# A change to a kernel

A Trainium2 kernel in Tile. Each change is traced through the code before it is run; then its result is given, and at the end why.

## The reference

~~~python
import numpy as np
import jax
import jax.numpy as jnp
def _softmax(x, axis=-1):
    return jax.nn.softmax(x, axis=axis)
def _gelu(x):
    return jax.nn.gelu(x, approximate=True)
def _silu(x):
    return jax.nn.silu(x)
def _sigmoid(x):
    return jax.nn.sigmoid(x)
def _layernorm(x, axis=-1, eps=1e-5):
    m = jnp.mean(x, axis=axis, keepdims=True)
    v = jnp.var(x, axis=axis, keepdims=True)
    return (x - m) / jnp.sqrt(v + eps)
def _scatter_add(tgt, idx, src, axis=0):
    return tgt.at[idx].add(src)
def _segment_sum(src, seg, n):
    return jax.ops.segment_sum(src, seg, n)
kernel_name = 'mk_conv_preact_d2_conv_nchw384_d61436'
def setup_inputs(seed: int = 0):
    np.random.seed(seed)
    _w = jnp.asarray
    def _rec_inputs():
        import jax
        import jax.numpy as jnp
        _gk = jax.random.key(seed)
        x = -0.0003483 + 1 * jax.random.normal(jax.random.fold_in(_gk, 1), (1, 384, 192, 192), jnp.float32)
        return x
    x = _rec_inputs()
    def _L0_conv_setup():
        import jax, jax.numpy as jnp
        import numpy as np
        from jax import lax
        DIM = 384
        HEADS = 8
        DS = 2
        def _topk_softmax(attn, kk):
            idx = lax.top_k(attn, kk)[1]
            mask = jax.nn.one_hot(idx, attn.shape[-1], dtype=attn.dtype).sum(-2)
            return jax.nn.softmax(jnp.where(mask > 0, attn, -jnp.inf), axis=-1)
        key = jax.random.key(seed)
        ks = jax.random.split(key, 6)
        d = DIM
        x = jax.random.normal(ks[0], (1, d, 192, 192), jnp.float32)
        w_qkv = jax.random.normal(ks[1], (3 * d, d), jnp.float32) * 0.02
        b_qkv = jnp.zeros((3 * d,), jnp.float32)
        w_dw = jax.random.normal(ks[2], (3 * d, 1, 3, 3), jnp.float32) * 0.1
        b_dw = jnp.zeros((3 * d,), jnp.float32)
        w_proj = jax.random.normal(ks[3], (d, d), jnp.float32) * 0.02
        b_proj = jnp.zeros((d,), jnp.float32)
        temperature = jnp.ones((HEADS, 1, 1), jnp.float32)
        a1 = jnp.array([0.2], jnp.float32)
        a2 = jnp.array([0.2], jnp.float32)
        a3 = jnp.array([0.2], jnp.float32)
        a4 = jnp.array([0.2], jnp.float32)
        return {'x': x, 'w_qkv': w_qkv, 'b_qkv': b_qkv, 'w_dw': w_dw, 'b_dw': b_dw, 'w_proj': w_proj, 'b_proj': b_proj, 'temperature': temperature, 'a1': a1, 'a2': a2, 'a3': a3, 'a4': a4}
    _L0_conv_all = _L0_conv_setup()
    _L0_conv_in = {k: v for k, v in _L0_conv_all.items() if k in ('w_qkv', 'b_qkv', 'w_dw', 'b_dw', 'w_proj', 'b_proj', 'temperature', 'a1', 'a2', 'a3', 'a4', )}
    del _L0_conv_all
    def _L1_conv_setup():
        import jax, jax.numpy as jnp
        import numpy as np
        STRIDE = 1
        PAD = 3
        def _dwconv(x, w, stride, pad):
            C = x.shape[1]
            return jax.lax.conv_general_dilated(x, w, window_strides=(stride, stride), padding=[(pad, pad), (pad, pad)], dimension_numbers=('NCHW', 'OIHW', 'NCHW'), feature_group_count=C)
        key = jax.random.key(seed)
        k1, k2 = jax.random.split(key)
        x = jax.random.normal(k1, (16, 384, 64, 64), dtype=jnp.float32)
        k_sz = 7
        fan_out = 1 * k_sz * k_sz
        std = np.sqrt(2.0 / fan_out).astype(np.float32)
        weight = jax.random.normal(k2, (384, 1, k_sz, k_sz), dtype=jnp.float32) * std
        return {'x': x, 'weight': weight}
    _L1_conv_all = _L1_conv_setup()
    _L1_conv_in = {k: v for k, v in _L1_conv_all.items() if k in ('weight', )}
    del _L1_conv_all
    return {
        "x": x,
        "L0_conv_w_qkv": _L0_conv_in["w_qkv"],
        "L0_conv_b_qkv": _L0_conv_in["b_qkv"],
        "L0_conv_w_dw": _L0_conv_in["w_dw"],
        "L0_conv_b_dw": _L0_conv_in["b_dw"],
        "L0_conv_w_proj": _L0_conv_in["w_proj"],
        "L0_conv_b_proj": _L0_conv_in["b_proj"],
        "L0_conv_temperature": _L0_conv_in["temperature"],
        "L0_conv_a1": _L0_conv_in["a1"],
        "L0_conv_a2": _L0_conv_in["a2"],
        "L0_conv_a3": _L0_conv_in["a3"],
        "L0_conv_a4": _L0_conv_in["a4"],
        "L1_conv_weight": _L1_conv_in["weight"],
    }
def reference(x, L0_conv_w_qkv, L0_conv_b_qkv, L0_conv_w_dw, L0_conv_b_dw, L0_conv_w_proj, L0_conv_b_proj, L0_conv_temperature, L0_conv_a1, L0_conv_a2, L0_conv_a3, L0_conv_a4, L1_conv_weight):
    import jax
    import jax.numpy as jnp
    def _L0_conv_ref(x, w_qkv, b_qkv, w_dw, b_dw, w_proj, b_proj, temperature, a1, a2, a3, a4):
        import jax, jax.numpy as jnp
        import numpy as np
        from jax import lax
        DIM = 384
        HEADS = 8
        DS = 2
        def _topk_softmax(attn, kk):
            idx = lax.top_k(attn, kk)[1]
            mask = jax.nn.one_hot(idx, attn.shape[-1], dtype=attn.dtype).sum(-2)
            return jax.nn.softmax(jnp.where(mask > 0, attn, -jnp.inf), axis=-1)
        b, c, h, w = x.shape
        qkv = jnp.einsum('bchw,oc->bohw', x, w_qkv) + b_qkv[None, :, None, None]
        hs, ws = (h // DS, w // DS)
        qkv = qkv.reshape(b, 3 * c, hs, DS, ws, DS).max(axis=(3, 5))
        qkv = lax.conv_general_dilated(qkv, w_dw, (1, 1), 'SAME', feature_group_count=3 * c, dimension_numbers=('NCHW', 'OIHW', 'NCHW'))
        qkv = qkv + b_dw[None, :, None, None]
        q, k, v = jnp.split(qkv, 3, axis=1)
        hw = hs * ws
        C = c // HEADS
        q = q.reshape(b, HEADS, C, hw)
        k = k.reshape(b, HEADS, C, hw)
        v = v.reshape(b, HEADS, C, hw)
        q = q / jnp.clip(jnp.linalg.norm(q, axis=-1, keepdims=True), 1e-12)
        k = k / jnp.clip(jnp.linalg.norm(k, axis=-1, keepdims=True), 1e-12)
        attn = jnp.einsum('bhcn,bhdn->bhcd', q, k) * temperature[None]
        out = _topk_softmax(attn, C // 2) @ v * a1 + _topk_softmax(attn, C * 2 // 3) @ v * a2 + _topk_softmax(attn, C * 3 // 4) @ v * a3 + _topk_softmax(attn, C * 4 // 5) @ v * a4
        out = out.reshape(b, c, hs, ws)
        out = jax.nn.gelu(out, approximate=False)
        out = jnp.repeat(jnp.repeat(out, DS, axis=2), DS, axis=3)
        out = jnp.einsum('bchw,oc->bohw', out, w_proj) + b_proj[None, :, None, None]
        return out
    def _L1_conv_ref(x, weight):
        import jax, jax.numpy as jnp
        import numpy as np
        STRIDE = 1
        PAD = 3
        def _dwconv(x, w, stride, pad):
            C = x.shape[1]
            return jax.lax.conv_general_dilated(x, w, window_strides=(stride, stride), padding=[(pad, pad), (pad, pad)], dimension_numbers=('NCHW', 'OIHW', 'NCHW'), feature_group_count=C)
        w_sym = (weight + jnp.rot90(weight, k=1, axes=(2, 3)) + jnp.rot90(weight, k=2, axes=(2, 3)) + jnp.rot90(weight, k=3, axes=(2, 3))) * 0.25
        return _dwconv(x, w_sym, STRIDE, PAD)
    def _gn(v, G=32, eps=1e-5):
        B_, C_, H_, W_ = v.shape
        g = v.reshape(B_, G, C_ // G, H_, W_)
        m = jnp.mean(g, axis=(2, 3, 4), keepdims=True)
        s = jnp.var(g, axis=(2, 3, 4), keepdims=True)
        return ((g - m) / jnp.sqrt(s + eps)).reshape(v.shape)
    def _ln_c(v, eps=1e-6):
        m = jnp.mean(v, axis=1, keepdims=True)
        s = jnp.var(v, axis=1, keepdims=True)
        return (v - m) / jnp.sqrt(s + eps)
    def _ln_t(v, eps=1e-5):
        m = jnp.mean(v, axis=-1, keepdims=True)
        s = jnp.var(v, axis=-1, keepdims=True)
        return (v - m) / jnp.sqrt(s + eps)
    def _to_tokens(v):
        B_, C_, H_, W_ = v.shape
        return v.reshape(B_, C_, H_ * W_).transpose(0, 2, 1)
    def _from_tokens(t, like):
        B_, C_, H_, W_ = like.shape
        return t.transpose(0, 2, 1).reshape(B_, C_, H_, W_)
    x = x + _L0_conv_ref(_gn(x), L0_conv_w_qkv, L0_conv_b_qkv, L0_conv_w_dw, L0_conv_b_dw, L0_conv_w_proj, L0_conv_b_proj, L0_conv_temperature, L0_conv_a1, L0_conv_a2, L0_conv_a3, L0_conv_a4)
    x = x + _L1_conv_ref(_gn(x), L1_conv_weight)
    return x
~~~

## The kernel

This version passes the check below. Parts that the changes do not touch are left out, as marked.

~~~python
from contextlib import ExitStack
import concourse.bass as bass
import concourse.tile as tile
from concourse import mybir
from concourse.masks import make_identity
from concourse._compat import with_exitstack
F32 = mybir.dt.float32
AF = mybir.ActivationFunctionType
ALU = mybir.AluOpType
AX = mybir.AxisListType
P = 128
C = 384
KT = C // P
O3 = 3 * C
CT = O3 // P
HW = 192
PS = HW // 2
HEADS = 8
HC = C // HEADS
KKS = (HC // 2, HC * 2 // 3, HC * 3 // 4, HC * 4 // 5)
GROUPS = 32
GC = C // GROUPS
PR = 4
NB = PS // PR
# ... lines 25 to 32 left out
MEET = [
    [
        dt
        for dt in range(KT)
        if any(
            (TURN + ct * P + j) % C // HC in range(dt * P // HC, ((dt + 1) * P - 1) // HC + 1)
# ... lines 39 to 49 left out
KS = 7
TR = 32
NT = HW // TR
ED = 8
# ... lines 54 to 77 stand in the diff
@with_exitstack
def conv_preact_d2(
    ctx: ExitStack,
    tc: tile.TileContext,
    x: bass.AP,
    wqkvT: bass.AP,
    bqkv: bass.AP,
    wdw: bass.AP,
    bdw: bass.AP,
    wprojT: bass.AP,
    bproj: bass.AP,
    temp: bass.AP,
    a1: bass.AP,
    a2: bass.AP,
    a3: bass.AP,
    a4: bass.AP,
    w7: bass.AP,
    out: bass.AP,
):
    nc = tc.nc
    PSUM = bass.MemoryType.PSUM
    xv = x.rearrange("(t p) n -> p t n", p=P)
    const = ctx.enter_context(tc.tile_pool(name="const", bufs=1))
# ... lines 101 to 106 stand in the diff
    nc.vector.memset(ones, 1.0)
    halfneg = const.tile([P, KT], F32, name="halfneg")
    nc.vector.memset(halfneg, -0.5)
    halfpos = const.tile([P, 2 * KT], F32, name="halfpos")
    nc.vector.memset(halfpos, 0.5)
    gsel = const.tile([P, KT, C], F32, name="gsel")
    nc.gpsimd.memset(gsel, 1.0)
    for kt in range(KT):
        g = gsel[:, kt, :].rearrange("p (g j) -> p g j", j=GC)
        nc.gpsimd.affine_select(
            out=g, in_=g, compare_op=ALU.is_ge, fill=0.0, base=kt * P,
            pattern=[[-GC, GROUPS], [0, GC]], channel_multiplier=1,
        )
        nc.gpsimd.affine_select(
            out=g, in_=g, compare_op=ALU.is_ge, fill=0.0, base=GC - 1 - kt * P,
            pattern=[[GC, GROUPS], [0, GC]], channel_multiplier=-1,
        )
    hsel = const.tile([HEADS, C], F32, name="hsel")
    nc.gpsimd.memset(hsel, 1.0)
    hv = hsel.rearrange("p (g j) -> p g j", j=HC)
    nc.gpsimd.affine_select(
        out=hv, in_=hv, compare_op=ALU.is_equal, fill=0.0, base=0,
# ... lines 129 to 151 left out
    w7s = const.tile([P, KT, KS, KS], F32, name="w7s")
# ... lines 153 to 175 left out
        for kt in range(KT):
# ... lines 177 to 192 left out
    def along_free(dst, src, pool, name, tag=None, pin=lambda ins: ins):
# ... lines 194 to 204 left out
    ROW = (NT + 2) * (PS + 2)
    def row_tiles(pool, name, n):
        t = pool.tile([P, n * KT * ROW], F32, name=name)
        rows = [
# ... lines 209 to 212 left out
    vrows, rowbuf = row_tiles(rowp, "rows", 3)
# ... lines 214 to 243 left out
    spots = [rowbuf[:, k * 512 : (k + 1) * 512] for k in range(3 * KT * ROW // 512)]
# ... lines 245 to 252 left out
    keep = tc.keep_in_program_order
    with tc.tile_pool(name="stp", bufs=1) as stp, tc.tile_pool(name="xsp", bufs=5) as xsp:
# ... lines 255 to 314 left out
        mids = stp.tile([P, KT + 1], F32, name="mids0")
# ... lines 316 to 353 left out
        for kt in range(TWO):
            normed(kt, total(f"gs0_{kt}", 2, terms[kt]), mids[:, kt : kt + 1])
        for kt in range(TWO):
# ... lines 357 to 359 left out
        for lo, hi in ((0, 2 * C), (2 * C, O3)):
            for kt in range(TWO):
                nc.scalar.mul(wq[:, kt, lo:hi], wq[:, kt, lo:hi], rstd0[:, kt : kt + 1])
        def begin(i):
            b, ct, g = begun_qk[i]
            ps = next(large)
            rows = held[b].rearrange("p t (r c) -> p t r c", c=HW)
# ... lines 367 to 380 left out
        kt = TWO
        mid = mids[:, kt : kt + 1]
# ... lines 383 to 404 left out
        stats0, settled = normed(kt, ps, mid)
# ... lines 406 to 426 left out
    with tc.issue_after(loaded):
        whole = (C - TURN) // P
# ... lines 429 to 431 left out
        over = C - TURN - whole * P
        nc.sync.dma_start(wp[0:over, whole], wprojT[C - over :])
        nc.sync.dma_start(wp[over:P, whole], wprojT[0:TURN])
    sumd = const.tile([P, CT], F32, name="sumd")
    with tc.issue_after(settled):
        nc.vector.tensor_reduce(sumd, wd, AX.X, ALU.add)
    negb = const.tile([P, CT], F32, name="negb")
    bdb = const.tile([P, CT], F32, name="bdb")
    def fill(dst, ct, *shape):
# ... lines 441 to 443 left out
        src = ones[:, 0:n]
        if len(shape) == 2:
            src = src.rearrange("p (a b) -> p a b", b=shape[1])
        nc.scalar.mul(dst, src, negb[:, ct : ct + 1])
    def row_borders(tiles):
        for ct, t in enumerate(tiles):
# ... lines 450 to 456 stand in the diff
    def image_rows(ct, b, t0, nt):
        return bass.AP(
            x.tensor,
            x.offset + (ct * P * HW + t0 * TR + b * RB) * HW,
            [[HW * HW, P], [TR * HW, nt], [1, RB * HW]],
        )
    def convolve(i, t0, ct, xb, pin):
        b, rows = order[i], place(i)
        o = (2 * KT + ct) * P
        ps = pv.tile([P, UT, 512], F32, name=f"pv{b}_{t0}_{ct}", tag="pv")
        for u in range(UT):
            for kt in range(KT):
                pin(
                    nc.tensor.matmul(
                        ps[:, u, 0 : RB * HW], wq[:, kt, o : o + P], xb[:, u, kt, :],
# ... lines 472 to 474 left out
        pin(
            nc.vector.tensor_reduce(
                rows[ct][:, 1 + t0 : 1 + t0 + UT, 1 : PS + 1],
                ps[:, :, 0 : RB * HW].rearrange("p u (a w b) -> p u w a b", a=2, b=2),
                AX.XY,
# ... lines 480 to 483 left out
    def depthwise_v(i, ct, dys, pin=lambda ins: ins):
        b = order[i % NBC]
        if (i, ct) not in vbs:
            tag = f"vlast{i}" if i >= NBC - 1 else "vb"
            vbs[i, ct] = vp.tile(
                [P, NT, PS], F32, name=f"vb{i}_{ct}", tag=tag, bufs=KT if i >= NBC - 1 else 2 * KT
            )
        dst = vbs[i, ct]
        for dy in dys:
            r = b + dy - 1
            t0 = 1 + r // NBC
            rows = place(i + dy - 1)[ct]
            for j in range(3):
                src = rows[:, t0 : t0 + NT, j : j + PS]
                w = wd[:, 2 * KT + ct, 3 * dy + j : 3 * dy + j + 1]
                if (i, ct) in begun:
                    pin(nc.vector.scalar_tensor_tensor(dst, src, w, dst, ALU.mult, ALU.add))
                else:
                    begun.add((i, ct))
                    pin(
                        nc.vector.tensor_scalar(
                            dst, src, w, bdb[:, 2 * KT + ct : 2 * KT + ct + 1], ALU.mult, ALU.add
                        )
                    )
    with ExitStack() as bx:
        padp = bx.enter_context(tc.tile_pool(name="padp", bufs=1))
        qkp = bx.enter_context(tc.tile_pool(name="qkp", bufs=5))
# ... lines 511 to 516 stand in the diff
                keep(
                    nc.gpsimd.tensor_copy(
                        bass.AP(
                            g.tensor,
                            g.offset + (GP + ED - 1) * ED,
                            [g.ap[0], [ED, KS], [GP * ED, KS], [GP * ED + 1, ED]],
                        ),
                        w7s[:, kt].unsqueeze(3).to_broadcast([P, KS, KS, ED]),
# ... lines 525 to 527 left out
                cs = slice(kt * P, (kt + 1) * P)
                for i in range(1, WIN - 1):
                    f = row_of(i)
                    for k in range(2):
                        keep(nc.gpsimd.dma_start(
                            wt[k, f : f + ED, cs].rearrange("f c n -> c f n"),
                            bass.AP(
                                g.tensor,
                                g.offset + (k * GP * ED + i - 1) * ED,
                                [g.ap[0], [GP * ED, ED], [1, ED * ED]],
                            ),
                        ))
                    if i % 2 == 0:
                        yield
# ... lines 542 to 549 stand in the diff
                        )
        rings = [
# ... lines 552 to 555 left out
        def pinned(ins):
            keep(ins)
            while ins.ins.engine == mybir.EngineType.PE and between and next(between[0], between) is between:
                between.pop(0)
            return ins
        def pooled(b, ct, xb, taps):
            rows = xb.rearrange("p t (r c) -> p t r c", c=HW)
            t = ring[ct]
            r0 = 1 + b % 3 * PR
            for g in range(3):
                begun, there = sums_qk.pop((b, ct, g), (None, False))
                ps = begun
                if not there:
                    ps = next(large)
                    if begun is not None:
                        nc.scalar.copy(ps, begun)
# ... lines 572 to 601 left out
        def bordered(b, ct):
            t = ring[ct]
            row = slice(1, PS + 1)
# ... lines 605 to 610 left out
        def depthwise(b, ct, dst, pin):
            r0 = b % 3 * PR
            acc = sum_bank(b)[:, 0:C].rearrange("p (r c) -> p r c", c=PS)
            for tap in range(9):
                i, j = divmod(tap, 3)
                src = ring[ct][:, r0 + i : r0 + i + PR, j : j + PS]
# ... lines 617 to 692 left out
        def transposed(b, ct, dst):
# ... lines 694 to 700 left out
            flat = dst.rearrange("p h w -> p (h w)")
# ... lines 702 to 706 left out
            waiting.append(squared(b, ct, flat))
# ... lines 708 to 714 left out
        def unit(b, ct, tap):
# ... lines 716 to 718 left out
            dst = begun_dw[b, ct]
            flat = dst.rearrange("p h w -> p (h w)")
            r0 = b % 3 * PR
            i, j = divmod(tap, 3)
            src = ring[ct][:, r0 + i : r0 + i + PR, j : j + PS]
# ... lines 724 to 730 left out
            else:
                part = parts[turn_of_part % len(parts)]
# ... lines 733 to 749 left out
        def summed_up():
            for b in range(1, NB):
                for ct in (1, 2, 3, 5):
                    dst = begun_dw.pop((b, ct))
                    r0 = b % 3 * PR
                    acc = sum_bank(b)[:, 0:C].rearrange("p (r c) -> p r c", c=PS)
                    before = dst
                    for tap in range(AHEAD_TAPS[ct], 9):
                        i, j = divmod(tap, 3)
                        src = ring[ct][:, r0 + i : r0 + i + PR, j : j + PS]
# ... lines 760 to 791 left out
        flat = more.rearrange("p k n -> p (k n)")
# ... lines 793 to 857 left out
        for b in range(2):
            xb = held.pop(b)
            for ct in range(2 * KT):
                dst, taps = None, iter(())
                if b > 0:
                    dst = qkp.tile([P, PR, PS], F32, name=f"qk{b}_{ct}", tag="qk")
# ... lines 864 to 890 left out
        def share(n):
            b, pair, half = groups[n]
            product(bank_of(n), combos[:, pair, 0], mixes[half][:, 2], True)
            keep(nc.scalar.copy(shared5[n % 2], bank_of(n)[:, 0:HN]))
        def base(n):
            b, pair, half = groups[n]
            product(bank_of(n), wq_of(0, 2 * pair), block_of(xbs[b], 0, 0, half), True)
            keep(nc.scalar.copy((bank_b0, bank_b1)[n % 2][:, 0:HN], bank_of(n)[:, 0:HN]))
        def second(n):
            b, pair, half = groups[n]
# ... lines 901 to 918 left out
        for n, (b, pair, half) in enumerate(groups):
# ... lines 920 to 982 left out
            r0 = 1 + b % 3 * PR
            wide = added.rearrange("p k (h w e) -> p k h w e", w=PS // 2, e=2)
# ... lines 985 to 996 left out
        later = [u for s in range(3) for u in units_of(NB, s)]
# ... lines 998 to 1042 left out
    def attention(ap):
# ... lines 1044 to 1049 left out
        for i, (mt, r0, r1, h) in enumerate(PIECES):
# ... lines 1051 to 1059 left out
        after = ap.tile([P, HH], F32, name="after")
# ... lines 1061 to 1071 left out
        before, behind = [ap.tile([P, KT, HC], F32, name=n) for n in ("before", "behind")]
# ... lines 1073 to 1098 left out
        top = ap.tile([P, KT], F32, name="top")
# ... lines 1100 to 1118 left out
        for i, kk in enumerate(KKS):
# ... lines 1120 to 1125 left out
        flat = em.rearrange("p i t c -> p (i t) c")
# ... lines 1127 to 1136 left out
        for i, (mt, r0, r1, h) in enumerate(PIECES):
# ... lines 1138 to 1140 left out
        for dt in range(KT):
            lo, hi = dt * P // HC * HC, ((dt + 1) * P - 1) // HC * HC + HC
# ... lines 1143 to 1165 left out
        for kt in range(KT):
# ... lines 1167 to 1196 left out
    ysum = const.tile([P, KT, NBC, 2], F32, name="ysum")
    sqsum = const.tile([P, KT, NBC, 2], F32, name="sqsum")
    mid1 = const.tile([P, KT], F32, name="mid1")
    negmid = const.tile([P, KT], F32, name="negmid")
    gp = dx.enter_context(tc.tile_pool(name="gp", bufs=1))
    yp = dx.enter_context(tc.tile_pool(name="yp", bufs=3))
# ... lines 1203 to 1209 stand in the diff
    def attend(i, pin=lambda ins: ins):
        b = order[i % NBC]
        vb = [vbs.pop((i, ct)).rearrange("p t c -> p (t c)") for ct in range(KT)]
        gl = gp.tile([P, KT, PBC], F32, name=f"gl{b}", tag="gl")
        for h in range(2):
            for ct in range(KT):
                dts = MEET[ct]
                ps = ptr.tile([P, C], F32, name=f"po{b}_{ct}_{h}", tag="tr")
# ... lines 1218 to 1228 left out
    sdv = sd.rearrange("(r p) c n -> r c p n", p=ED)
    def dve_keep(ins):
        return keep(ins) if ins.ins.engine == mybir.EngineType.DVE else ins
    def project(i, ot, gl, pin=lambda ins: ins):
        b = order[i % NBC]
# ... lines 1234 to 1253 left out
    def load_r(i, ot):
        if i == NBC - 1:
            return xvs[:, :, ot]
        xr = xp2.tile([P, NT, RB * HW], F32, name=f"xr{order[i % NBC]}_{ot}", tag="xr")
        nc.sync.dma_start(xr, image_rows(ot, order[i % NBC], 0, NT))
        return xr
    def residual(i, ot, y, xr, pin):
        b = order[i % NBC]
        flat = sxs[(i * KT + ot) % len(sxs)]
        xq = xr.rearrange("p t (a j e) -> p a t j e", a=RB, e=ED)
        for a in range(RB):
            for e in (1, 0):
# ... lines 1266 to 1272 stand in the diff
                        y,
                        ALU.add,
                    )
# ... lines 1276 to 1281 left out
            nc.vector.tensor_tensor(m, m, chmean[:, ot : ot + 1], ALU.add)
            nc.vector.tensor_scalar_mul(negmid[:, ot : ot + 1], m, -1.0)
        for a in range(RB):
# ... lines 1285 to 1291 stand in the diff
                )
            )
            if a == 0:
# ... lines 1295 to 1310 stand in the diff
    spare = [(NBC, ct, dy) for ct in range(KT) for dy in (1, 2)]
    spare += [(NBC - 1, ct, 2) for ct in range(KT)]
    spare += [()] * (NBC - AHEAD - 1 - len(spare)) + [(NBC - 1, 0, 0)]
    for i in range(AHEAD, NBC):
# ... lines 1315 to 1345 left out
    for j, dys in ((NBC - 2, (2,)), (NBC - 1, (0, 1))):
        for ct in range(KT):
            depthwise_v(j, ct, dys[1:] if (j, ct) == (NBC - 1, 0) else dys, keep)
    before = [()] * KT
    for j in range(NBC - 2, NBC + 1):
        gl = attend(j, keep)
        after = []
        for ot in range(KT):
# ... lines 1354 to 1359 left out
            if (j, ot) == (NBC - 2, 1):
                for ct in range(KT):
                    depthwise_v(NBC, ct, (0,), keep)
        before = after
# ... lines 1364 to 1367 left out
    psx.close()
    with ExitStack() as ex_:
        fixed = ex_.enter_context(tc.tile_pool(name="fixed", bufs=1))
# ... lines 1371 to 1394 stand in the diff
        def queue(n):
            engine = nc.sync if n < 2 else nc.scalar
            return lambda dst, src: keep(engine.dma_start(dst, src))
        def load_w(n):
            w = wbufs[n % len(wbufs)]
            queue(n)(
                w.rearrange("p b c n -> p b (c n)"), wt[:, :, span(n)].rearrange("b k c n -> k b (c n)")
            )
# ... lines 1403 to 1419 stand in the diff
            mains[n] = load_main(n)
        mv1 = const.tile([P, KT, 2], F32, name="mv1")
        yt = const.tile([P, KT], F32, name="yt")
        nc.vector.tensor_reduce(yt, ysum.rearrange("p t b h -> p t (b h)"), AX.X, ALU.add)
        nc.vector.scalar_tensor_tensor(
            mv1[:, :, 0], yt, 1.0 / (PS * PS), chmean, ALU.mult, ALU.add
        )
        nc.vector.tensor_reduce(mv1[:, :, 1], sqsum.rearrange("p t b h -> p t (b h)"), AX.X, ALU.add)
        nc.vector.tensor_tensor(yt, mv1[:, :, 0], mid1, ALU.subtract)
        nc.vector.tensor_tensor(yt, yt, yt, ALU.mult)
        nc.vector.scalar_tensor_tensor(
            mv1[:, :, 1], mv1[:, :, 1], 1.0 / (HW * HW), yt, ALU.mult, ALU.subtract
        )
        mean1 = const.tile([P, KT], F32, name="mean1")
        rstd1 = const.tile([P, KT], F32, name="rstd1")
        def busy(ps, n):
            for _ in range(n):
                keep(nc.tensor.matmul(ps[:, 0:H], wp[:, 0, 0:P], wp[:, 1, 0:H], start=True, stop=True))
        with tc.tile_pool(name="gps1", bufs=1, space=PSUM) as gps:
            ps = over_groups(gps, mid1.unsqueeze(2), 1, "gs_mid1")
            gmid = const.tile([P, KT], F32, name="gmid")
            nc.vector.tensor_scalar_mul(gmid, ps[:, :, 0], 1.0 / GC)
            busy(gps.tile([P, 512], F32, name="busy"), 16)
            ps = over_groups(gps, about(mv1, gmid, "1"), 2, "gs1")
            norm_of(ps, gmid, mean1, rstd1, "1")
# ... lines 1445 to 1466 stand in the diff
            keep(nc.vector.tensor_scalar_mul(dg, ident, src[:, kt : kt + 1]))
            return dg
        def along(dst, src, kt):
            ps = pc.tile([P, 2, 512], F32, name=f"al{kt}", tag="pc")
# ... lines 1471 to 1494 stand in the diff
        off1 = const.tile([P, KT], F32, name="off1")
# ... lines 1496 to 1554 stand in the diff
        def swapped(n, apart):
            res = outp.tile([P, NT, RQ, HW], F32, name=f"res{n}", tag="res")
            for k in range(NT):
                keep(
                    nc.vector.transpose(
                        res[:, k].rearrange("p r (j q) -> p j r q", q=ED)[:, :, ::-1],
# ... lines 1561 to 1573 stand in the diff
            if n + 2 < steps:
# ... lines 1575 to 1582 stand in the diff
            for q in range(CB // 2):
                ps = pc.tile([P, 2, 512], F32, name=f"pc{n}_{q}", tag="pc")
# ... lines 1585 to 1597 stand in the diff
                c = n * CB + 2 * q
                o = n % 2 * CB + 2 * q
                src = ps[:, :, 0 : 2 * NT * NJ].rearrange("p k (t n) -> p k t n", t=NT)
                dst = apart[:, :, o : o + 2].rearrange("p t k n -> p k t n")
                if q == 3:
                    keep(nc.vector.tensor_scalar_mul(dst, src, rb[:, c : c + 1]))
                else:
# ... lines 1605 to 1622 stand in the diff
                swapping = swapped(n // 2, apart)
        for _ in swapping:
# ... lines 1625 to 1675 left out
~~~

## The check

Each version is built for the chip and then run in the instruction-level simulator with its race detector on. The run must end, and the outputs must be finite and agree with the reference within bounds. A version can fail by a data race, a semaphore race, a deadlock, NaN or inf, wrong values, a read of memory that it has not written, or a refusal by the build. The simulator fills memory that was never written with NaN and refuses most reads of bytes that still belong to an earlier tile. Tile gives a tile its slot at its first write; tiles of one tag take their slots in the order in which the code first writes them, while other ready work may be reordered; a deadlock over slots is found when the kernel is built. The race detector takes semaphore waits and drains, with what follows from them, as order. Queue order serves between TensorE's matmuls and transposes, except in the row-tile case below; on another engine it does not order a compute instruction's write after an earlier compute instruction's read, whatever the distance. It also counts as data races, when nothing orders them, two engines on one PSUM bank and 32-partition quadrant, reads included; two matmuls from different row tiles of one tiling mode into one bank and quadrant; and two Pool instructions in which different Q7 cores both read or both write the same 16 partitions, the cores being counted from each operand's start partition. A wait on an engine's compute instruction covers its earlier compute instructions. Most reads of SBUF or PSUM bytes last written under another tensor's name are refused, padding included.

## Change 1, to the kernel above

~~~diff
--- before.py
+++ after.py
@@ -54,24 +54,25 @@
 NJ = HW // ED
 JP = NJ + 1
 STRIPS = NT * JP
-PLACES = {1: 0, 2: STRIPS, 3: 2 * STRIPS, 0: 3 * STRIPS, 4: 3 * STRIPS + JP}
-SLOTS = 4 * NT + 1
-FIRST_ROW, LAST_ROW = 3 * NT, 4 * NT
+PITCH = 160
+PLACES = {1: 0, 2: PITCH, 3: 2 * PITCH, 0: 3 * PITCH, 4: 3 * PITCH + JP}
+RUN = 3 * PITCH + STRIPS + JP + 1
+FIRST, LAST = PLACES[0], PLACES[0] + STRIPS
 TURNS = ((1, 2), (3, 0))
-RUN = SLOTS * JP
 HALO = KS // 2
 Q = 32
 RQ = Q // ED
 WIN = 2 * ED
 GP = 3 * ED - 3
 ONE = (WIN - 1) * ED
+ROWS = 6
 def row_of(i):
-    return (0, 2, 1, 3)[i // RQ] * Q + i % RQ * ED
+    return (1, 2, 0, 3)[i // RQ] * Q + i % RQ * ED
 RB = 2
 NBC = TR // RB
 PBC = NT * PS
 UT = 2
-FIRST = NBC - 3
+AT_FIRST = NBC - 3
 CB = 8
 CO = 16
 Z = 512
@@ -101,6 +102,7 @@
     dram = ctx.enter_context(tc.tile_pool(name="dram", bufs=1, space=bass.MemoryType.DRAM))
     sd = dram.tile([ED * ED, C, RUN], F32, name="sd")
     wt = dram.tile([2, P, C, ED * ED], F32, name="wt")
+    marks = dram.tile([ROWS, RUN], F32, name="marks")
     ident = const.tile([P, P], F32, name="ident")
     make_identity(nc, ident)
     ones = const.tile([P, P], F32, name="ones")
@@ -450,7 +452,7 @@
             fill(t[:, :, 0 : PS + 2 : PS + 1], 2 * KT + ct, NT + 2, 2)
             fill(t[:, 0, :], 2 * KT + ct, PS + 2)
             fill(t[:, NT + 1, :], 2 * KT + ct, PS + 2)
-    order = [(FIRST + i) % NBC for i in range(NBC)]
+    order = [(AT_FIRST + i) % NBC for i in range(NBC)]
     def place(i):
         i %= NBC
         return vrows[i] if i < 2 else vrows[2 + (i - 2) % 3]
@@ -511,6 +513,28 @@
         trp = bx.enter_context(tc.tile_pool(name="trp", bufs=1))
         gwp = bx.enter_context(tc.tile_pool(name="gwp", bufs=1))
         def weights():
+            top, bottom = FIRST, PLACES[3] + STRIPS - JP
+            for f0, f1 in ((0, 4), (4, ROWS)):
+                g = gwp.tile([P, WIN, GP, ED], F32, name=f"marks{f0}", tag="g")
+                line = g.rearrange("p w g e -> p (w g e)")[0:1]
+                keep(nc.gpsimd.memset(line, 0.0))
+                for f in range(f0, f1):
+                    row = line[:, (f - f0) * RUN : (f - f0 + 1) * RUN]
+                    if f == 0:
+                        spots = [row]
+                    elif f == 1:
+                        spots = [
+                            row[:, PLACES[u] + j : PLACES[u] + j + STRIPS - JP * (u > 0) + 1 : JP]
+                            for u in range(4) for j in (0, JP - 1)
+                        ]
+                    else:
+                        at = (top, bottom)[f % 2]
+                        spots = [row[:, at : at + JP : JP - 1 if f > 3 else 1]]
+                    for spot in spots:
+                        keep(nc.gpsimd.memset(spot, 1.0))
+                keep(nc.gpsimd.dma_start(
+                    marks[f0:f1], line[:, 0 : (f1 - f0) * RUN].rearrange("p (f n) -> p f n", n=RUN)
+                ))
             for kt in range(KT):
                 g = gwp.tile([P, WIN, GP, ED], F32, name=f"g{kt}", tag="g")
                 keep(nc.gpsimd.memset(g, 0.0))
@@ -542,8 +566,14 @@
         with tc.issue_after(loaded):
             for kt in range(KT):
                 cs = slice(kt * P, (kt + 1) * P)
+                for r0, at in ((0, FIRST), (RQ, LAST)):
+                    for r in range(r0, r0 + RQ, 2):
+                        nc.sync.dma_start(
+                            sd[r * ED : (r + 2) * ED, cs, at : at + JP].rearrange("f c n -> c f n"),
+                            z[:, 0 : 2 * ED * JP].rearrange("p (f n) -> p f n", n=JP),
+                        )
                 for b in range(2):
-                    for f in (0, ONE):
+                    for f in (row_of(0), ONE):
                         nc.sync.dma_start(
                             wt[b, f : f + ED, cs].rearrange("f c n -> c f n"),
                             z.rearrange("p (f n) -> p f n", f=ED),
@@ -1203,7 +1233,7 @@
     sxp = dx.enter_context(tc.tile_pool(name="sxp", bufs=1))
     sxs = []
     for i in range(3):
-        t = sxp.tile([P, JP + RB * ED * STRIPS + JP], F32, name=f"sx{i}")
+        t = sxp.tile([P, 1 + RB * ED * STRIPS + PITCH - STRIPS], F32, name=f"sx{i}")
         nc.gpsimd.memset(t, 0.0)
         sxs.append(t)
     junk = wq[:, 0:2, 0 : ED // 2 * NT * NJ].rearrange("p k (n j) -> p k n j", j=NJ)
@@ -1266,7 +1296,7 @@
                 pin(
                     nc.vector.tensor_tensor(
                         bass.AP(
-                            flat.tensor, flat.offset + JP + (a * ED + e) * STRIPS,
+                            flat.tensor, flat.offset + 1 + (a * ED + e) * STRIPS,
                             [flat.ap[0], [JP, NT], [1, NJ], [2 * STRIPS, ED // 2]],
                         ),
                         xq[:, a, :, :, e:ED:2],
@@ -1285,7 +1315,7 @@
             pin(
                 nc.scalar.activation(
                     junk,
-                    flat[:, JP + a * ED * STRIPS : JP + (a + 1) * ED * STRIPS].rearrange(
+                    flat[:, 1 + a * ED * STRIPS : 1 + (a + 1) * ED * STRIPS].rearrange(
                         "p (k n j) -> p k n j", k=2, j=JP
                     )[:, :, :, 0:NJ],
                     AF.Square, bias=negmid[:, ot : ot + 1], accum_out=sqsum[:, ot, b, a : a + 1],
@@ -1295,16 +1325,15 @@
                 yield
         cs = slice(ot * P, (ot + 1) * P)
         u, r = divmod(b * RB + RQ, ED)
-        lead = JP * (u == 4)
-        o = PLACES[u] - lead
-        n = STRIPS + JP * (u % 4 == 0)
+        o, n = PLACES[u], STRIPS if u % 4 == 0 else PITCH
+        engine = nc.gpsimd if i < NBC else nc.sync
         for a in range(RB):
             for e in (0, RQ):
-                nc.gpsimd.dma_start(
+                engine.dma_start(
                     sdv[r + a, cs, RQ - e : ED - e, o : o + n],
                     bass.AP(
                         flat.tensor,
-                        flat.offset + JP + (a * ED + e) * STRIPS - (e > 0) - lead,
+                        flat.offset + 1 + (a * ED + e) * STRIPS - (e > 0),
                         [flat.ap[0], [STRIPS, RQ], [1, n]],
                     ),
                 )
@@ -1371,24 +1400,67 @@
         wbufs = [fixed.tile([P, 2, CB, ED * ED], F32, name=f"w_{i}") for i in range(3)]
         wide = ex_.enter_context(tc.tile_pool(name="wide", bufs=1))
         eye = wide.tile([P, 2, ED, RQ], F32, name="eye")
-        mask = wide.tile([P, 2], F32, name="mask")
-        mb, sb, rb = [wide.tile([P, C], F32, name=name) for name in ("mb", "sb", "rb")]
-        mm = wide.tile([P, C, 2], F32, name="mm")
-        offs = wide.tile([P, KT, ED * ED], F32, name="offs")
+        mids = wide.tile([P, GROUPS, 2, ED * RQ], F32, name="mids")
+        sb, rb = [wide.tile([P, C], F32, name=name) for name in ("sb", "rb")]
+        edges = wide.tile([P, KT, 2, ROWS, ED * ED], F32, name="edges")
         datap = ex_.enter_context(tc.tile_pool(name="datap", bufs=1))
-        mainbufs = [datap.tile([P, CB, SLOTS, JP], F32, name=f"main{i}") for i in range(3)]
+        mainbufs = [datap.tile([P, CB, RUN], F32, name=f"main{i}") for i in range(3)]
         outp = ex_.enter_context(tc.tile_pool(name="outp", bufs=2))
         for k in range(2):
             for h in range(2):
                 nc.gpsimd.tensor_copy(
                     eye[:, k, h * RQ : (h + 1) * RQ],
-                    ident[:, (1 + h) * Q : (2 + h) * Q].rearrange("k (r p) -> k r p", p=ED)[
+                    ident[:, 2 * h * Q : (2 * h + 1) * Q].rearrange("k (r p) -> k r p", p=ED)[
                         :, ::-1, (1 - k) * RQ : (2 - k) * RQ
                     ],
                 )
-        for k in range(2):
-            hits = ident.rearrange("k (r p) -> k r p", p=ED)[:, :, k * RQ : (k + 1) * RQ]
-            nc.vector.tensor_reduce(mask[:, k : k + 1], hits, AX.XY, ALU.add)
+        ge = nc.gpsimd
+        few = HALO * HALO
+        table = wide.tile([P, KT, HALO + 2 * few], F32, name="table")
+        sums_of, firsts_of, lasts_of = [
+            table[:, :, a : a + n] for a, n in ((0, HALO), (HALO, few), (HALO + few, few))
+        ]
+        cumul = wide.tile([P, KT, HALO, KS], F32, name="cumul")
+        with tc.issue_after(settled):
+            ge.tensor_copy(cumul[:, :, 0], w7s[:, :, 0])
+            for k in range(1, HALO):
+                ge.tensor_tensor(cumul[:, :, k], cumul[:, :, k - 1], w7s[:, :, k], ALU.add)
+            for name, at in ((firsts_of, lambda m: m), (lasts_of, lambda m: KS - 1 - m)):
+                grid = name.rearrange("p t (k m) -> p t k m", m=HALO)
+                ge.tensor_copy(grid[:, :, :, 0], cumul[:, :, :, at(0)])
+                for m in range(1, HALO):
+                    ge.tensor_tensor(
+                        grid[:, :, :, m], grid[:, :, :, m - 1], cumul[:, :, :, at(m)], ALU.add
+                    )
+            ge.tensor_copy(sums_of, cumul[:, :, :, 0])
+            for m in range(1, KS):
+                ge.tensor_tensor(sums_of, sums_of, cumul[:, :, :, m], ALU.add)
+            ge.memset(edges, 0.0)
+        grid = edges.rearrange("p t b f (r q) -> p t b f r q", q=ED)
+        low, high = slice(0, HALO), slice(ED - HALO, ED)
+        def place_edge(dst, src):
+            for kt in range(KT):
+                ge.tensor_copy(dst[:, kt], src[:, kt])
+        def lined(b, f, r, q, dim, back):
+            src = sums_of[:, :, ::-1] if back else sums_of
+            place_edge(grid[:, :, b, f, r, q], src.unsqueeze(dim).to_broadcast(
+                [P, KT, HALO, ED] if dim == 3 else [P, KT, ED, HALO]
+            ))
+        every = slice(0, ED)
+        lined(0, 1, every, low, 2, True)
+        lined(1, 1, every, high, 2, False)
+        lined(0, 2, high, every, 3, False)
+        lined(0, 3, low, every, 3, True)
+        corner = {}
+        for name, t in (("f", firsts_of), ("l", lasts_of)):
+            corner[name] = t.rearrange("p t (k m) -> p t k m", m=HALO)
+        place_edge(grid[:, :, 0, 4, high, low], corner["f"][:, :, :, ::-1])
+        place_edge(grid[:, :, 1, 4, high, high], corner["l"])
+        place_edge(grid[:, :, 0, 5, low, low], corner["l"][:, :, ::-1, ::-1])
+        place_edge(grid[:, :, 1, 5, low, high], corner["f"][:, :, ::-1])
+        for b in range(2):
+            for f in (4, 5):
+                ge.tensor_scalar_mul(edges[:, :, b, f], edges[:, :, b, f], -1.0)
         steps = C // CB
         def span(n):
             return slice(n * CB, (n + 1) * CB)
@@ -1403,17 +1475,12 @@
             return w
         def load_main(n):
             main = mainbufs[n % len(mainbufs)]
-            for k in range(2):
-                queue(n)(
-                    main[2 * k * Q : (2 * k + 1) * Q].rearrange("p c t j -> p c (t j)"),
-                    sd[k * Q : (k + 1) * Q, span(n)],
-                )
+            queue(n)(main[Q : 3 * Q], sd[:, span(n)])
             return main
         ws, mains = {0: load_w(0)}, {}
         for main in mainbufs:
             nc.sync.dma_start(
-                main[ONE : ONE + 1].rearrange("p c t j -> p (c t j)"),
-                ones[0 : CB * 5, 0 : RUN // 5],
+                main[ONE : ONE + ROWS], marks.unsqueeze(1).to_broadcast([ROWS, CB, RUN])
             )
         for n in range(2):
             ws[n] = ws[n] if n == 0 else load_w(n)
@@ -1445,22 +1512,35 @@
         std1 = const.tile([P, KT], F32, name="std1")
         def tiled(kt):
             return slice(kt * P, (kt + 1) * P)
-        def middle(n):
+        half = (ED + 1) * RQ
+        def middle(n, add):
+            centre = ws[n].rearrange("p b c n -> p b (c n)")
             for i in range(0, CB, 4):
-                c = n * CB + i
-                for k in range(2):
-                    mid = ws[n][0 : 3 * Q, k, i : i + 4].rearrange(
-                        "p c (r q) -> p (c r) q", q=ED
-                    )[:, :, k * RQ : (k + 1) * RQ]
-                    keep(
-                        nc.vector.scalar_tensor_tensor(
-                            mid,
-                            eye[0 : 3 * Q, k].rearrange("p r q -> p (r q)").unsqueeze(1).to_broadcast(
-                                [3 * Q, 4, ED * RQ]
-                            ),
-                            sb[0 : 3 * Q, c : c + 1], mid, ALU.mult, ALU.add,
-                        )
-                    )
+                g = (n * CB + i) // GC
+                mid = bass.AP(
+                    ws[n].tensor, ws[n].offset + i * ED * ED,
+                    [[ws[n].ap[0][0], 3 * Q], [CB * ED * ED + RQ, 2], [ED, 4 * ED], [1, RQ]],
+                )
+                keep(
+                    add(
+                        mid, mid,
+                        mids[0 : 3 * Q, g].unsqueeze(2).to_broadcast([3 * Q, 2, 4, ED * RQ]),
+                        ALU.add,
+                    )
+                )
+        def middles(kt):
+            lo, hi = [-(-k * P // GC) for k in (kt, kt + 1)]
+            n = hi - lo
+            keep(
+                nc.vector.tensor_tensor(
+                    mids[:, lo:hi].rearrange("p g b n -> p g (b n)"),
+                    eye.rearrange("p b r q -> p (b r q)").unsqueeze(1).to_broadcast(
+                        [P, n, 2 * ED * RQ]
+                    ),
+                    sb[:, lo * GC : hi * GC : GC].unsqueeze(2).to_broadcast([P, n, 2 * ED * RQ]),
+                    ALU.mult,
+                )
+            )
         pc = ex_.enter_context(tc.tile_pool(name="pc", bufs=4, space=PSUM))
         def diagonal(src, kt):
             dg = wide.tile([P, P], F32, name=f"al_dg{kt}", tag="al_dg", bufs=3)
@@ -1471,24 +1551,13 @@
             dg = diagonal(src, kt)
             keep(nc.tensor.matmul(ps[:, 0, 0:P], ones, dg, start=True, stop=True))
             return lambda: keep(nc.vector.tensor_copy(dst[:, tiled(kt)], ps[:, 0, 0:P]))
-        def masked(kt):
-            keep(
-                nc.vector.tensor_tensor(
-                    mm[:, tiled(kt), :],
-                    mb[:, tiled(kt)].unsqueeze(2).to_broadcast([P, P, 2]),
-                    mask.unsqueeze(1).to_broadcast([P, P, 2]),
-                    ALU.mult,
-                )
-            )
         idle = pc.tile([P, 2, 512], F32, name="idle", tag="pc")
         busy(idle[:, 0], 2)
-        along(mb, mean1, 0)()
-        busy(idle[:, 0], 2)
-        masked(0)
         nc.vector.reciprocal(std1, rstd1)
         along(sb, std1, 0)()
-        busy(idle[:, 0], 3)
-        middle(0)
+        busy(idle[:, 0], 5)
+        middles(0)
+        middle(0, nc.vector.tensor_tensor)
         sumw = const.tile([P, KT], F32, name="sumw")
         with tc.issue_after(settled):
             nc.vector.tensor_reduce(sumw, w7s.rearrange("p t a b -> p t (a b)"), AX.X, ALU.add)
@@ -1496,59 +1565,60 @@
         nc.vector.tensor_tensor(sumw, sumw, mean1, ALU.mult)
         nc.vector.tensor_tensor(off1, mean0, std1, ALU.mult)
         nc.vector.tensor_tensor(off1, off1, sumw, ALU.subtract)
-        nc.vector.tensor_scalar_mul(offs[:, 0, :], ones[:, 0 : ED * ED], off1[:, 0:1])
+        def edged(kt):
+            keep(
+                nc.vector.tensor_scalar_mul(
+                    edges[:, kt].rearrange("p b f n -> p (b f n)"),
+                    edges[:, kt].rearrange("p b f n -> p (b f n)"), mean1[:, kt : kt + 1],
+                )
+            )
+            keep(
+                nc.vector.tensor_scalar_mul(
+                    edges[:, kt, 0, 0], ones[:, 0 : ED * ED], off1[:, kt : kt + 1]
+                )
+            )
+            for b in range(2):
+                keep(
+                    (nc.sync, nc.scalar)[b].dma_start(
+                        wt[b, ONE : ONE + ROWS, tiled(kt)].rearrange("f c n -> c f n"),
+                        edges[:, kt, b],
+                    )
+                )
+        edged(0)
         for n in ws:
             nc.sync.dma_start(
-                ws[n][ONE : ONE + 1, 0], offs[span(n), 0, :]
+                ws[n][ONE : ONE + ROWS].rearrange("p b c n -> p b (c n)"),
+                wt[:, ONE : ONE + ROWS, span(n)].rearrange("b k c n -> k b (c n)"),
             )
         along(rb, rstd1, 0)()
         for kt in range(1, KT):
-            nc.vector.tensor_scalar_mul(offs[:, kt, :], ones[:, 0 : ED * ED], off1[:, kt : kt + 1])
-        nc.sync.dma_start(wt[0, ONE].rearrange("(t p) n -> p t n", p=P), offs)
-        def borders(n, engines):
-            main, cs = mains[n], span(n)
-            for engine, base, slot in zip(engines, (0, 2 * Q), (FIRST_ROW, LAST_ROW)):
-                ends = main[base : base + Q, :, :, 0 : JP : JP - 1]
-                keep(
-                    engine.tensor_tensor(
-                        ends, ends,
-                        mm[base : base + Q, cs].unsqueeze(2).to_broadcast([Q, CB, SLOTS, 2]),
-                        ALU.add,
-                    )
-                )
-                keep(
-                    engine.tensor_copy(
-                        main[base : base + Q, :, slot],
-                        mb[base : base + Q, cs].unsqueeze(2).to_broadcast([Q, CB, JP]),
-                    )
-                )
+            edged(kt)
         def below(n, copy, base, rows, cs=slice(0, CB)):
             main = mains[n]
-            to = main[base + Q : base + Q + rows, cs].rearrange("p c t j -> p c (t j)")
-            src = main[base : base + rows, cs].rearrange("p c t j -> p c (t j)")
-            keep(copy(to[:, :, 0 : 2 * STRIPS], src[:, :, STRIPS : 3 * STRIPS]))
-            dims = list(src.ap)
+            to, src = main[base[0] : base[0] + rows, cs], main[base[1] : base[1] + rows, cs]
+            keep(copy(to[:, :, 0 : 2 * PITCH], src[:, :, PITCH : 3 * PITCH]))
+            turns = to[:, :, 2 * PITCH : 4 * PITCH].rearrange("p c (k n) -> p c k n", k=2)
             keep(
                 copy(
-                    to[:, :, 2 * STRIPS : 4 * STRIPS].rearrange("p c (k n) -> p c k n", k=2),
+                    turns[:, :, :, 0:STRIPS],
                     bass.AP(
                         src.tensor, src.offset + PLACES[4],
-                        [dims[0], dims[1], [-PLACES[4], 2], [1, STRIPS]],
+                        [src.ap[0], src.ap[1], [-PLACES[4], 2], [1, STRIPS]],
                     ),
                 )
             )
-        def stored(n, res, k):
-            for quad in range(P // Q):
+        def stored(n, res, part):
+            for quad in part:
                 h, g = divmod(quad, 2)
-                for kk in range(3 * k, 3 * k + 3):
-                    row = TURNS[h][k] * ED + (1 - g) * RQ + 2 * (kk % 3) * TR
+                for k in range(2):
+                    row = TURNS[h][k] * ED + (1 - g) * RQ
                     keep(
                         nc.sync.dma_start(
                             bass.AP(
                                 out.tensor, out.offset + (n * CO * HW + row) * HW,
-                                [[HW * HW, CO], [TR * HW, 2], [1, RQ * HW]],
+                                [[HW * HW, CO], [TR * HW, NT], [1, RQ * HW]],
                             ),
-                            res[quad * Q : (quad + 1) * Q, kk].rearrange("p r n -> p (r n)"),
+                            res[quad * Q + k : (quad + 1) * Q : 2].rearrange("p t r n -> p t (r n)"),
                         )
                     )
         columns = 2 * NJ
@@ -1561,13 +1631,12 @@
                         apart[:, k].rearrange("p c (s j) -> p j (c s)", j=NJ),
                     )
                 )
-                if k % 3 == 2:
-                    stored(n, res, k // 3)
                 yield
-        borders(0, (nc.gpsimd, nc.vector))
+            stored(n, res, (0, 2, 1, 3))
+        LOWER = ((0, Q), Q), ((3 * Q, 2 * Q), KS * ED - Q)
         for cs in (slice(0, 2), slice(2, CB)):
-            below(0, nc.gpsimd.tensor_copy, 0, Q, cs)
-            below(0, nc.scalar.copy, 2 * Q, KS * ED - Q, cs)
+            below(0, nc.gpsimd.tensor_copy, *LOWER[0], cs)
+            below(0, nc.scalar.copy, *LOWER[1], cs)
         swapping = iter(())
         later = {2 * kt: kt for kt in range(1, KT)}
         for n in range(steps):
@@ -1575,8 +1644,8 @@
                 ws[n + 2] = load_w(n + 2)
                 mains[n + 2] = load_main(n + 2)
             if n + 1 < steps:
-                borders(n + 1, (nc.gpsimd, nc.gpsimd))
-                below(n + 1, nc.gpsimd.tensor_copy, 0, Q)
+                middle(n + 1, nc.gpsimd.tensor_tensor)
+                below(n + 1, nc.gpsimd.tensor_copy, *LOWER[0])
             w, main = ws.pop(n), mains.pop(n)
             if n % 2 == 0:
                 apart = outp.tile([P, NT, CO, columns], F32, name=f"apart{n}", tag="apart")
@@ -1585,13 +1654,15 @@
                 for k in range(2):
                     i = 2 * q + k
                     for j in range(2):
-                        rows = ONE + 1 - j
                         for h in range(2):
                             keep(
                                 nc.tensor.matmul(
                                     ps[h * 2 * Q : (h + 1) * 2 * Q, k, 0 : 2 * NT * NJ],
-                                    w[0:rows, j, i],
-                                    main[0:rows, i, 2 * NT * h : 2 * NT * (h + 1), j : j + NJ],
+                                    w[0 : ONE + ROWS, j, i],
+                                    bass.AP(
+                                        main.tensor, main.offset + i * RUN + 2 * h * PITCH + j,
+                                        [[main.ap[0][0], ONE + ROWS], [JP, NT], [PITCH, 2], [1, NJ]],
+                                    ),
                                     start=(j == 0), stop=(j == 1), skip_group_check=True,
                                 )
                             )
@@ -1605,18 +1676,17 @@
                     keep(nc.scalar.mul(dst, src, rb[:, c : c + 1]))
                 next(swapping, None)
                 if q == 0 and n + 1 < steps:
-                    middle(n + 1)
-                    below(n + 1, nc.scalar.copy, 2 * Q, KS * ED - Q)
+                    below(n + 1, nc.scalar.copy, *LOWER[1])
                 if q == 1 and n in later:
-                    dgs = [diagonal(v, later[n]) for v in (mean1, std1, rstd1)]
+                    dgs = [diagonal(v, later[n]) for v in (std1, rstd1)]
             if n in later:
                 ps = pc.tile([P, 2, 512], F32, name=f"al{later[n]}", tag="pc")
                 for i, dg in enumerate(dgs):
                     cs = slice(i * P, (i + 1) * P)
                     keep(nc.tensor.matmul(ps[:, 0, cs], ones, dg, start=True, stop=True))
-                for i, d in enumerate((mb, sb, rb)):
+                for i, d in enumerate((sb, rb)):
                     keep(nc.vector.tensor_copy(d[:, tiled(later[n])], ps[:, 0, i * P : (i + 1) * P]))
-                masked(later[n])
+                middles(later[n])
             if n % 2:
                 for _ in swapping:
                     pass
~~~

### Trace

1. Hunks in order.
 - Constants: `PITCH` 160 and `PLACES` {1:0, 2:160, 3:320, 0:480, 4:505}. `RUN` = 480+150+25+1 = 656, `FIRST` 480, `LAST` 630, `ROWS` 6, new `row_of`, `AT_FIRST`.
 - DRAM tile `marks` [6, 656]; `sd` becomes [64, 384, 656].
 - `weights()` writes marks through two new tiles of tag `g`.
 - Zero DMAs into `sd` at 480 and 630, and into `wt` at `row_of(0)` and 120.
 - `sx` tiles shrink to 1+2400+10 = 2411 elements; the offsets in `residual` move.
 - Store widths become 150 or 160, and the engine is sync for i ≥ NBC.
 - Final stage: `mids`, `edges`, `table` and `cumul` replace `mask`, `mb`, `mm` and `offs`. There is one main load to partitions 32..95, and marks go to 120..125.
 - `middle`, `middles`, `edged`, `below` and `stored` are rewritten; matmuls contract 126 rows.

2. Window rows. `row_of(0)` = 32, i=4 gives 64, i=8 gives 0, i=12 gives 96, i=15 gives 120. `sd` rows 0..31 load at partitions 32..63 and rows 32..63 at 64..95. `below` copies 32..63 to 0..31 and 64..87 to 96..119. This agrees with the weights, and `row_of(0)` and 120..127 receive zeros from `z`. Partitions 0..125 of `main` all have a writer.

3. Marks. A `g` tile has 16·21·8 = 2688 elements per partition; four rows need 2624, so they fit. `keep(nc.gpsimd.memset(line, 0.0))` covers the line first. The largest strided spot is u=0, j=24: slice 504:655, last element 654. The DMA pairs [4,656] with [1,4,656]; the removed passing code paired `(c t j)` of one partition with `ones[0 : CB * 5, 0 : RUN // 5]`, so equal element counts with different shapes are accepted. `spots` is local to the generator.

4. Matmul columns. Order is (t, turn, n), 6·2·24 = 288 columns, inside one bank. Last column for h=1, j=1: 480+125+1+23 = 629. h=0 reads units 1 and 2, h=1 reads 3 and 0, which agrees with `TURNS`. The transpose then puts (channel, turn) on 32 partitions; `res[quad * Q + k : (quad + 1) * Q : 2]` picks 16 channels of turn k, with six strips of 768 elements. The step of two is in dim 0 of a DMA operand, so no later dim steps a partition.

5. Do the edge values restore the padding? With zero padding the missing term is +mean · (outside weights), less the double counted corner. Output row index r is reversed, so r=5..7 are image rows 2..0 and need 1..3 outside rows; `cumul[0..2]` supplies them unreversed. Left columns q=0..2 need 3..1, and `back=True` reverses. The corner tables use rotational symmetry, and rows 4 and 5 are scaled by -1. Marks at column 0 meet j=0, and marks at column 24 meet j=1. Row 0 is all ones, with `off1` in half 0 and zero in half 1. The values are right.

6. `middle`. Centre rows y=0..3 lie at 64..95, y=4..7 at 0..31; `ident[:, 2*h*Q ...]` with the reversal selects those. `mid` is [96,2,32,4] beside [96,2,4,32]; the removed instruction likewise paired `(c r) q` with `[3 * Q, 4, ED * RQ]`, and the flat orders match. Four channels starting at a multiple of four stay in a group of 12. `middles` covers groups 0..10, 11..21, 22..31; kt=1 reads `sb` 132..252, written at n=2, before group 11 is needed. The Pool form has two SBUF operands and no PSUM.

7. Edge DMAs. `edged(0)` writes `wt` 120..125 and the patch into `ws[0]`, `ws[1]` reads them afterwards; n ≥ 2 loads come after all `edged` calls. These are DRAM and SBUF tiles, whose semaphores are generated from access history. The final `stored` runs after six yields, when the generator is resumed or drained. No missing order appears.

8. Stores from `flat`. The farthest is a=1, e=4: start 1+1800-1 = 1800, last strip +450, +160 = 2410, within 2411. The extra ten elements are the next strip or memset zeros, so finite.

9. Is every byte of `sd` written before it is read? `queue(n)(main[Q : 3 * Q], sd[:, span(n)])` reads columns 0..655 of all 64 rows. Writers:
 - units 1, 2, 3 with n=160 cover 0..479 for every r;
 - unit 4 (r=0..3) covers 505..654, and `z` covers 480..504 there;
 - unit 0 (r=4..7) covers 480..629, and `z` at `LAST` covers 630..654.
 Column 655 has no writer in any row. The version before had `RUN` 625 and wrote 450..624 with n=175 for both units 0 and 4, leaving no hole; the `+ 1` in `RUN` creates it.

10. Is column 655 consumed by compute? `below` reads up to 505+149 = 654 and the matmul up to 629, so no engine uses it. The DMA itself, however, reads four unwritten bytes per (row, channel) from the DRAM tile. No printed line initialises `sd` otherwise. The Trainium skill does not say how the check treats a copy of such bytes; the stated check counts a read of memory not written as a failure.

11. Space. `wide` grows by 3132 floats and the mains by 2976 bytes, about 15.5 KB. Main 62976, `outp` 73728, weights 12288 and `wide` about 22.8 KB sum to about 172 KB of about 213 KB. The remaining const tiles are partly left out, so the total cannot be formed.

12. Weighing. Arithmetic, orders and shapes close. The one concrete fault is column 655 of `sd`, read on every schedule by the first `load_main`, before any output. The forecast is a refused read of unwritten memory, with some chance that a never-consumed copy is tolerated.

Verdict before the run: it reads memory that it has not written, or goes out of bounds (chance of passing: 42 in 100).

### Result

The version produced NaN or inf.

~~~text
NonfiniteError: sd_60 has 512 nan elements, 0.1524390243902439%
~~~

## Trying a fix

Steps 9 and 10 found it. `sd_60` is `sd`; 512 is 64 rows times `CB` 8 channels, and the percentage gives 64 · 8 · 656 elements, so one column per run, 655. Ending `RUN` after `LAST` plus `JP`, at 655, removes it; nothing printed uses that column.

~~~diff
--- before.py
+++ after.py
@@ -57,5 +57,5 @@
 PITCH = 160
 PLACES = {1: 0, 2: PITCH, 3: 2 * PITCH, 0: 3 * PITCH, 4: 3 * PITCH + JP}
-RUN = 3 * PITCH + STRIPS + JP + 1
+RUN = 3 * PITCH + STRIPS + JP
 FIRST, LAST = PLACES[0], PLACES[0] + STRIPS
 TURNS = ((1, 2), (3, 0))
~~~

Every column 0 to 654 of `sd` has a writer. The largest mark is at 654, `below` ends its source at 505 + 150 = 655, and the matmul stops at 629, so the shorter run holds them all. Tiles only shrink, and an odd run of 625 passed before. What remains is a fault in the rewritten final stage that the first load hid, such as a race or a wrong edge value. Chance of passing: 77 in 100.

The patched version passed the check.

The run confirms that with rows of 655 columns the NaN is gone and the rest of the change passes in the simulator; the patched version was not run on a chip. The patch cures the fault. "nothing printed uses that column" is too wide: `load_main` copied it and the `marks` rows spanned it, though no instruction computed with it. Limiting the load to the written columns would be another place.

## Why change 1 failed

The deciding rule comes from the stated check and the message: memory never written holds NaN, and a DMA that reads it fails, even if nothing consumes the copied bytes. Before the change the last store ran to the end of the row, 450 + 175 = 625 = `RUN`, so the whole-row load met only written columns. On a chip the stale column would be harmless (not run), since no instruction computes with it.

The trace in hindsight. The forecast was right about the fault, and step 9 decided it. Step 12 expected "a refused read of unwritten memory"; the true report is a `NonfiniteError` that counts NaN elements. Step 10 left open whether a copy whose extra column no engine uses is tolerated; the result settles that it is not. The patched version's pass settles the remaining doubts for the simulator: the edge values in step 5, the `middle` shapes in step 6, and the space total that step 11 could not form. Steps 5 and 11 leaned partly on left-out lines, the symmetry of `w7s` and the constant tiles.

To carry over. When a DRAM scratch row is re-pitched or lengthened, list every writer's column interval for each class of rows and compare their union with the interval that the whole-row load reads, even for columns that no compute instruction uses.
